# A change to a kernel

A Trainium2 kernel in raw Bass. Each change is traced through the code before it is run; then its result is given, and at the end why.

## The inputs

From the reference program:

~~~python
kernel_name = 'mk_decoder_postln_d1_seqx_r8_ba1f30'
~~~

The reference program's inputs, by name, type and shape:

~~~text
x: float32 [32, 64, 512]
ctx_4096: float32 [32, 64, 512]
L0_attn_q_codes: int32 [512, 4096]
L0_attn_q_scales: float32 [4, 4096]
L0_attn_k_codes: int32 [512, 1024]
L0_attn_k_scales: float32 [4, 1024]
L0_attn_v_codes: int32 [512, 1024]
L0_attn_v_scales: float32 [4, 1024]
L0_attn_o_codes: int32 [4096, 512]
L0_attn_o_scales: float32 [32, 512]
L0_ffn_Wg: float32 [1376, 512]
L0_ffn_Wu: float32 [1376, 512]
L0_ffn_Wd: float32 [512, 1376]
L0_ffn_ag: float32 [1376]
L0_ffn_au: float32 [1376]
L0_ffn_ad: float32 [512]
~~~

## The kernel

This version passes the check below. Parts that the changes do not touch are left out, as marked.

~~~python
import numpy as np
from contextlib import ExitStack
import concourse.bass as bass
from concourse import mybir
F32 = mybir.dt.float32
F16 = mybir.dt.float16
BF16 = mybir.dt.bfloat16
I32 = mybir.dt.int32
ALU = mybir.AluOpType
ACT = mybir.ActivationFunctionType
AX = mybir.AxisListType
P = 128
BATCH, SEQ, HID = 32, 64, 512
NH, NKV, HD = 32, 8, 128
REP = NH // NKV
TOK = BATCH * SEQ
TILES = TOK // P
KC = HID // P
QKV = (REP + 2) * HD
ROT = (REP + 1) * HD
GROUP_W = KC * QKV + REP * HID
CHUNK = 640
NCHUNK = GROUP_W // CHUNK
UNITS = NKV * TILES
STEP = 4
XB = STEP * P
INTER = 1376
IC = -(-INTER // P)
ILAST = INTER - (IC - 1) * P
FFN_W = 2 * KC * INTER + IC * HID
FCH = UNITS // STEP - TILES // STEP
WSCALE = 64.0
EPS = 1e-5
def in_range(n, lo, hi):
    return not isinstance(n, int) or lo <= n < hi
def last(end, step):
    return end - step + 1
def above(n, count):
    return not isinstance(n, int) or count > 0
def attention(nc, keep, x_nat, x_t, w_codes, w_scales, cos_d, sin_d, mask_d, ident_d, ffn_d):
    acc, xth, xtl, ffn_w, ident = keep["acc"], keep["xth"], keep["xtl"], keep["ffn_w"], keep["ident"]
    with ExitStack() as ctx:
        def sb(name, shape, dt):
            return ctx.enter_context(nc.sbuf_tensor(name, shape, dt))
        def pb(name, cols):
            return ctx.enter_context(nc.psum_tensor(name, [P, cols], F32))
        def sem(name):
            return ctx.enter_context(nc.semaphore(name))
# ... lines 49 to 55 left out
        cos = sb("cos", [P, ROT], F32)
        sin = sb("sin", [P, ROT], F32)
        mask32 = sb("mask32", [P, SEQ], F32)
        mask = sb("mask", [P, REP * SEQ], BF16)
        identb = sb("identb", [P, P], BF16)
# ... lines 61 to 84 left out
        const_in = sem("const_in")
        xt_in = [sem("xt_in0"), sem("xt_in1")]
        x_in = sem("x_in")
        chunk_in = [sem("chunk_in0"), sem("chunk_in1")]
        ffn_in = sem("ffn_in")
        consts = sem("consts")
        xth_ready, xtl_ready = sem("xth_ready"), sem("xtl_ready")
        w32_ready, wh_ready, wl_ready = sem("w32_ready"), sem("wh_ready"), sem("wl_ready")
# ... lines 93 to 103 left out
        def wcol(n, at):
            return (n // TILES) % 2 * GROUP_W + at
        def by_sequence(tile):
            return tile.rearrange("p (h b q) -> p b h q", h=REP, b=2)
# ... lines 108 to 111 left out
        def _(sp):
            def load_chunk(c, buf):
                if above(c, c - 1):
                    sp.wait_ge(w32_ready, c - 1)
                sp.dma_start(codes[:, buf, :], w_codes[bass.ds(c, 1), :, :].rearrange("a p f -> p (a f)")
                             ).then_inc(chunk_in[buf], 16)
                sp.dma_start(scales[:, buf, :], w_scales[bass.ds(c, 1), :].to_broadcast([P, CHUNK])
                             ).then_inc(chunk_in[buf], 16)
            load_chunk(0, 0)
            load_chunk(1, 1)
            for dst, src in ((cos, cos_d), (sin, sin_d), (mask32, mask_d), (ident, ident_d)):
                sp.dma_start(dst[:], src).then_inc(const_in, 16)
            sp.dma_start(acc[:], x_nat.rearrange("t p f -> p t f")).then_inc(x_in, 16)
            with sp.Fori(2, last(NKV * NCHUNK, 2), 2) as c:
                load_chunk(c, 0)
                load_chunk(c + 1, 1)
        @block.gpsimd
        def _(pool):
            def load_x(i):
                if i >= 2:
                    pool.wait_ge(xtl_ready, i - 1)
                pool.dma_start(xt32[:, i % 2], x_t[:, :, i * XB:(i + 1) * XB].rearrange("k p c -> p k c")
                               ).then_inc(xt_in[i % 2], 16)
            load_x(0)
            load_x(1)
            def slot(n, par, load_ffn):
                if load_ffn is not None:
                    if above(n, load_ffn):
                        pool.wait_ge(ffn_ready, load_ffn)
                    pool.dma_start(ffn32[:], ffn_d[bass.ds(load_ffn, 1), :, :].rearrange("a p f -> p (a f)")
                                   ).then_inc(ffn_in, 16)
                if in_range(n, 1, UNITS + 1):
                    pool.wait_ge(inv_ready, n)
                    if above(n, n - 1):
                        pool.wait_ge(p_t, n - 1)
                    nc.gpsimd.tensor_tensor(
                        probn[:], prob[:],
                        inv[:, 1 - par, :].unsqueeze(2).to_broadcast([P, REP, SEQ]),
                        ALU.mult).then_inc(prob_ready, 1)
                if in_range(n, 0, UNITS):
                    pool.wait_ge(rot_parts, 2 * n + 2)
                    if above(n, n):
                        pool.wait_ge(qk_t, n)
                    nc.gpsimd.tensor_tensor(rot[:], rot_c[:], rot_s[:], ALU.add).then_inc(rotated, 1)
            def body(n0, ffn):
                for j in range(STEP):
                    slot(n0 + j, j % 2, n0 // STEP if ffn and j == 0 else None)
            for j in range(STEP):
                slot(j, j % 2, 0 if j == 0 else None)
                if j + 2 < TOK // XB:
                    load_x(j + 2)
            with pool.Fori(STEP, last(UNITS - TILES, STEP), STEP) as n0:
                body(n0, True)
            with pool.Fori(UNITS - TILES, last(UNITS, STEP), STEP) as n0:
                body(n0, False)
            slot(UNITS, 0, None)
        @block.scalar
        def _(act):
            act.wait_ge(const_in, 64)
            nc.scalar.activation(identb[:], ident[:], ACT.Copy)
            nc.scalar.activation(mask[:].rearrange("p (h k) -> p h k", h=REP),
                                 mask32[:].unsqueeze(1).to_broadcast([P, REP, SEQ]), ACT.Copy).then_inc(consts, 1)
            def chunk_high(c, buf):
                act.wait_ge(w32_ready, c + 1)
                nc.scalar.activation(wh[:, bass.ds(c % (2 * NCHUNK) * CHUNK, CHUNK)], w32[:, buf, :],
                                     ACT.Copy, scale=WSCALE).then_inc(wh_ready, 1)
            def x_high(i):
                act.wait_ge(xt_in[i % 2], 16 * (i // 2 + 1))
                nc.scalar.activation(xth[:, :, i * XB:(i + 1) * XB], xt32[:, i % 2], ACT.Copy).then_inc(xth_ready, 1)
            for c in range(NCHUNK):
                chunk_high(c, c % 2)
                if c == 0:
                    x_high(0)
            def slot(n, par, chunk, buf):
                if in_range(n, 1, UNITS + 1):
                    act.wait_ge(qk_t, n)
                    nc.scalar.activation(qkh[:], ps_qk[:, 0:ROT], ACT.Copy).then_inc(qkh_ready, 1)
                    act.wait_ge(max_ready, n)
                    if above(n, n - 1):
                        act.wait_ge(prob_ready, n - 1)
                    for h in range(REP):
                        e = nc.scalar.activation(prob[:, h, :], ps_s[:, h * SEQ:(h + 1) * SEQ], ACT.Exp,
                                                 bias=negmax[:, 1 - par, h:h + 1],
                                                 accum_out=sums[:, 1 - par, h:h + 1])
                    e.then_inc(exp_ready, 1)
                if chunk is not None:
                    chunk_high(chunk, buf)
                if in_range(n, 1, UNITS + 1):
                    act.wait_ge(p_t, n)
                    if above(n, n - 1):
                        act.wait_ge(pv_done, n - 1)
                    nc.scalar.activation(pth[:], ps_p, ACT.Copy).then_inc(pth_ready, 1)
                if in_range(n, 0, UNITS):
                    act.wait_ge(rot_parts, 2 * n + 2)
                    if above(n, n - 1):
                        act.wait_ge(pv_done, n - 1)
                    nc.scalar.activation(vh[:, par, :], ps_qkv[:, ROT:QKV], ACT.Copy,
                                         scale=1.0 / WSCALE).then_inc(vh_ready, 1)
                if in_range(n, 1, UNITS + 1):
                    act.wait_ge(pv_done, n)
                    nc.scalar.activation(by_sequence(oth[:, 1 - par, :]), ps_o_view, ACT.Copy).then_inc(oth_ready, 1)
# ... lines 213 to 228 left out
        def _(dve):
# ... lines 230 to 253 left out
            def slot(n, par, chunk, buf, final=False):
# ... lines 255 to 281 left out
                if final:
                    tile_statistics(nc, acc, keep["stats"], (n + 2 * TILES - 3) % TILES)
                if in_range(n, 0, UNITS):
                    dve.wait_ge(qkv_done, n + 1)
                    if above(n, n):
                        dve.wait_ge(rotated, n)
                    nc.vector.tensor_tensor(rot_c[:], ps_qkv[:, 0:ROT], cos[:], ALU.mult).then_inc(rot_parts, 1)
                    src = ps_qkv[:, 0:ROT].rearrange("p (i two) -> p two i", two=2)
                    dst = rot_s[:].rearrange("p (i two) -> p two i", two=2)
# ... lines 291 to 307 left out
            def body(n0, chunks):
                for j in range(STEP):
                    slot(n0 + j, j % 2, n0 // 2 + NCHUNK + j // 2 if chunks and j % 2 == 0 else None, j // 2,
                         not chunks)
# ... lines 312 to 320 left out
                slot(n, n % 2, None, 0, True)
        @block.tensor
        def _(pe):
            pe.wait_ge(consts, 1)
            def slot(n, par):
                first = isinstance(n, int) and n == 0
                def qkv(chunks):
# ... lines 328 to 403 left out
                if in_range(n, 0, UNITS):
                    pe.wait_ge(rotated, n + 1)
                    if above(n, n):
                        pe.wait_ge(qkl_ready, n)
                    for h in range(REP):
                        pair = ps_qk[:, h // 2 * 2 * P:(h // 2 + 1) * 2 * P]
                        nc.tensor.transpose(pair.rearrange("p (b h q) -> p h b q", b=2, h=2)[:, h % 2],
                                            rot[:, h * P:(h + 1) * P], ident[:])
                    nc.tensor.transpose(ps_qk[:, REP * P:ROT], rot[:, REP * P:ROT], ident[:]).then_inc(qk_t, 1)
            for n in range(STEP):
                slot(n, n % 2)
# ... lines 415 to 420 left out
def tile_statistics(nc, acc, stats, t):
    return nc.vector.bn_stats(stats[:, bass.ds(t, 1), :].rearrange("p a f -> p (a f)"),
                              acc[:, bass.ds(t, 1), :].rearrange("p a f -> p (a f)"))
# ... lines 424 to 441 left out
def normalise(nc, out, tile, meanvar, rstd, t):
    mean = meanvar[:, bass.ds(t, 1), 0:1].rearrange("p a f -> p (a f)")
    return nc.vector.tensor_scalar(out, tile, mean, rstd[:, bass.ds(t, 1)], ALU.subtract, ALU.mult)
def cross_attention(nc, keep, ctx_nat, ctx_t):
    acc, ident = keep["acc"], keep["ident"]
    SCALE = float(SEQ) ** -0.5
    VC = SEQ + 1
    FILLS = 7
    with ExitStack() as ctx:
        def sb(name, shape, dt):
            return ctx.enter_context(nc.sbuf_tensor(name, shape, dt))
        def pb(name, cols, dt=F32):
            return ctx.enter_context(nc.psum_tensor(name, [P, cols], dt))
        def sem(name):
            return ctx.enter_context(nc.semaphore(name))
        stats = keep["stats"]
        meanvar = sb("meanvar1", [P, TILES, 2], F32)
        work = sb("work1", [P, 4, TILES], F32)
        rstd = sb("rstd1", [P, TILES], F32)
        identh = sb("identh", [P, P], F16)
        ct32 = sb("ct32", [P, 2, TOK], F32)
        vth = sb("vth", [P, KC, BATCH, VC], F16)
        vtl = sb("vtl", [P, KC, BATCH, SEQ], F16)
        ctx32 = sb("ctx32", [P, 2, HID], F32)
        q_pair = sb("q_pair", [P, 4, HID], F16)
        k_pair = sb("k_pair", [P, 4, HID], F16)
        q_high = sb("q_high", [P, 4, HID], F16)
        k_low = sb("k_low", [P, 4, HID], F16)
        negmax = sb("negmax1", [P, 2, KC], F32)
        negmax_parts = sb("negmax_parts", [P, 2, KC, 2], F16)
        e32 = sb("e32", [P, 2, HID], F32)
# ... lines 473 to 481 left out
        stat = sem("stat1")
        root = sem("root1")
        ct_in = [sem("ct_in0"), sem("ct_in1")]
        vth_ready, vtl_ready = sem("vth_ready"), sem("vtl_ready")
        ctx_in = [sem("ctx_in0"), sem("ctx_in1")]
        fills = sem("fills")
        ident_ready = sem("ident_ready")
        x1_ready = sem("x1_ready")
        high_ready, low_ready = sem("high_ready"), sem("low_ready")
        smax_done, max_ready, parts_ready, parts_t, row_ready = (
            sem("smax_done"), sem("max_ready1"), sem("parts_ready"), sem("parts_t"), sem("row_ready"))
        s_done, exp_ready, ph_ready, pl_ready = sem("s_done"), sem("exp_ready1"), sem("ph_ready"), sem("pl_ready")
        pv_done, inv_ready, un_ready, un_t, x_added = (
            sem("pv_done1"), sem("inv_ready1"), sem("un_ready"), sem("un_t"), sem("x_added"))
        def mine(b):
            return slice(0, SEQ) if b % 2 == 0 else slice(SEQ, P)
        def other(b):
            return slice(SEQ, P) if b % 2 == 0 else slice(0, SEQ)
        block = ctx.enter_context(nc.Block())
        def run(eng, slot, first, end):
            for s in range(first, 4):
                slot(s, s % 4)
            with eng.Fori(4, last(BATCH - 4, 4), 4) as s0:
                for j in range(4):
                    slot(s0 + j, j)
            for s in range(BATCH - 4, end):
                slot(s, s % 4)
        @block.sync
        def _(sp):
            def load_t(k):
                if k >= 2:
                    sp.wait_ge(vtl_ready, k - 1)
                sp.dma_start(ct32[:, k % 2, :], ctx_t[k, :, :]).then_inc(ct_in[k % 2], 16)
            def load(t, buf):
                if above(t, 2 * t - 2):
                    sp.wait_ge(low_ready, 2 * t - 2)
                sp.dma_start(ctx32[:, buf, :], ctx_nat[bass.ds(t, 1), :, :].rearrange("a p f -> p (a f)")
                             ).then_inc(ctx_in[buf], 16)
            load(0, 0)
            load(1, 1)
            for k in range(KC):
                load_t(k)
            with sp.Fori(2, last(TILES, 2), 2) as t:
                load(t, 0)
                load(t + 1, 1)
        @block.gpsimd
        def _(pool):
            filled = 0
            for what, value in [(q_high[:], 0.0), (k_low[:], 0.0), (vth[:, :, :, SEQ:VC], 1.0)] + [
                    (q_high[other(i).start:other(i).start + 2, i, :], 1.0) for i in range(4)]:
                if filled:
                    pool.wait_ge(fills, filled)
                nc.gpsimd.memset(what, value).then_inc(fills, 1)
                filled += 1
            def slot(s, j):
                if in_range(s, 2, BATCH + 2):
                    for mc in range(KC):
                        pool.wait_ge(ph_ready, (s - 2) * KC + mc + 1)
                        nc.gpsimd.tensor_tensor(pl[:, j % 2, mc, :], e32[:, mc % 2, :], ph[:, j % 2, mc, :],
                                                ALU.subtract).then_inc(pl_ready, 1)
            run(pool, slot, 0, BATCH + 2)
        @block.scalar
        def _(act):
            nc.scalar.activation(identh[:], ident[:], ACT.Copy).then_inc(ident_ready, 1)
            act.wait_ge(stat, TILES + 1)
            nc.scalar.activation(work[:, 1, :], work[:, 0, :], ACT.Sqrt).then_inc(root, 1)
            def prepare(b, j, part):
                if part == 0:
                    act.wait_ge(x1_ready, b // 2 + 1)
                    if above(b, KC * (b - 3)):
                        act.wait_ge(s_done, KC * (b - 3))
                    nc.scalar.activation(q_pair[mine(j), j, :], acc[mine(j), bass.ds(b // 2, 1), :]
                                         .rearrange("p a f -> p (a f)"), ACT.Copy).then_inc(high_ready, 1)
                else:
                    act.wait_ge(ctx_in[j // 2], b // 4 * 16 + 16)
                    nc.scalar.activation(k_pair[mine(j), j, :], ctx32[mine(j), j // 2, :],
                                         ACT.Copy).then_inc(high_ready, 1)
            def ctx_high(k):
                act.wait_ge(ct_in[k % 2], 16 * (k // 2 + 1))
                nc.scalar.activation(vth[:, k, :, 0:SEQ], ct32[:, k % 2, :].rearrange("p (b c) -> p b c", b=BATCH),
                                     ACT.Copy).then_inc(vth_ready, 1)
            prepare(0, 0, 0)
            prepare(0, 0, 1)
            def slot(s, j):
                for mc in range(KC):
                    if mc < 2 and in_range(s, 0, BATCH - 1):
                        prepare(s + 1, (j + 1) % 4, mc)
                    if in_range(s, 2, BATCH + 2):
                        c = (s - 2) * KC + mc
                        act.wait_ge(s_done, c + 1)
                        if above(c, c - 1):
                            act.wait_ge(pl_ready, c - 1)
                        nc.scalar.activation(e32[:, mc % 2, :], ps_e[mc % 2][:], ACT.Exp,
                                             scale=SCALE).then_inc(exp_ready, 1)
                        if mc == 0 and above(s, s - 3):
                            act.wait_ge(pv_done, s - 3)
                        act.wait_ge(exp_ready, c + 1)
                        nc.scalar.activation(ph[:, j % 2, mc, :], e32[:, mc % 2, :], ACT.Copy).then_inc(ph_ready, 1)
                if isinstance(s, int) and s < 2:
                    ctx_high(2 * s)
                    ctx_high(2 * s + 1)
            run(act, slot, 0, BATCH + 2)
        @block.vector
        def _(dve):
            done = norm_variance(nc, dve, stats, meanvar, work, stat, 0)
            dve.wait_ge(root, 1)
            norm_rstd(nc, dve, rstd, work, stat, done)
            def norm(t):
                tile = acc[:, bass.ds(t, 1), :].rearrange("p a f -> p (a f)")
                normalise(nc, tile, tile, meanvar, rstd, t).then_inc(x1_ready, 1)
            norm(0)
            norm(1)
            dve.wait_ge(fills, FILLS)
            def prepare(b, j, part):
                if part == 0:
                    dve.wait_ge(high_ready, 2 * b + 1)
                    dve.wait_ge(x1_ready, b // 2 + 1)
                    nc.vector.tensor_tensor(q_pair[other(j), j, :], acc[mine(j), bass.ds(b // 2, 1), :]
                                            .rearrange("p a f -> p (a f)"), q_pair[mine(j), j, :], ALU.subtract)
                elif part == 1:
                    nc.vector.tensor_copy(q_high[mine(j), j, :], q_pair[mine(j), j, :])
                    dve.wait_ge(high_ready, 2 * b + 2)
                    nc.vector.tensor_copy(k_pair[other(j), j, :], k_pair[mine(j), j, :])
                else:
                    nc.vector.tensor_tensor(k_low[mine(j), j, :], ctx32[mine(j), j // 2, :],
                                            k_pair[mine(j), j, :], ALU.subtract).then_inc(low_ready, 1)
            def ctx_low(k):
                dve.wait_ge(vth_ready, k + 1)
                nc.vector.tensor_tensor(vtl[:, k, :, :], ct32[:, k % 2, :].rearrange("p (b c) -> p b c", b=BATCH),
                                        vth[:, k, :, 0:SEQ], ALU.subtract).then_inc(vtl_ready, 1)
            for part in range(3):
                prepare(0, 0, part)
            def slot(s, j):
# ... lines 615 to 625 left out
                                                negate=True).then_inc(max_ready, 1)
                    if mc > 0 and in_range(s, 0, BATCH - 1):
                        prepare(s + 1, (j + 1) % 4, mc - 1)
                if isinstance(s, int) and s < 2:
                    ctx_low(2 * s)
                    ctx_low(2 * s + 1)
                if in_range(s, 0, BATCH):
                    dve.wait_ge(max_ready, KC * (s + 1))
                    if above(s, s - 1):
# ... lines 635 to 654 left out
                                            ALU.mult).then_inc(un_ready, 1)
                if j % 2 == 1 and in_range(s, 5, BATCH + 5):
                    tile_statistics(nc, acc, stats, (s - 5) // 2)
            run(dve, slot, 0, BATCH + 4)
        @block.tensor
        def _(pe):
            pe.wait_ge(fills, FILLS)
            pe.wait_ge(ident_ready, 1)
            def attend(s, j, n):
                if not in_range(s, 3, BATCH + 3):
                    return
                b3 = (j - 3) % 4
                if n == 0:
                    pe.wait_ge(pl_ready, KC * (s - 2))
                    if isinstance(s, int) and s == 3:
                        pe.wait_ge(vtl_ready, KC)
                    if above(s, s - 4):
                        pe.wait_ge(un_ready, s - 4)
                out = ps_v[b3 % 2]
# ... lines 674 to 684 left out
            def slot(s, j):
                if in_range(s, 1, BATCH + 1):
                    pe.wait_ge(parts_ready, 2 * s)
                    if above(s, s - 1):
                        pe.wait_ge(row_ready, s - 1)
                    for n in range(KC):
                        m = nc.tensor.transpose(ps_n[0:2, n * P:(n + 1) * P],
                                                negmax_parts[:, (j - 1) % 2, n, :], identh[:])
                    m.then_inc(parts_t, 1)
                for mc in range(KC):
                    cols = slice(mc * P, (mc + 1) * P)
                    if in_range(s, 2, BATCH + 2):
                        i = (j - 2) % 4
                        if mc == 0:
                            pe.wait_ge(row_ready, s - 1)
                        c = (s - 2) * KC + mc
                        if above(c, c - 1):
                            pe.wait_ge(exp_ready, c - 1)
                        nc.tensor.matmul(ps_e[mc % 2][:], q_pair[:, i, cols], k_pair[:, i, :], start=True, stop=False)
                        nc.tensor.matmul(ps_e[mc % 2][:], q_high[:, i, cols], k_low[:, i, :], start=False,
                                         stop=True).then_inc(s_done, 1)
                    if in_range(s, 0, BATCH):
                        if mc == 0:
                            pe.wait_ge(low_ready, s + 1)
                        c = s * KC + mc
                        if above(c, c - 1):
                            pe.wait_ge(max_ready, c - 1)
                        nc.tensor.matmul(ps_s[mc % 2][:], k_pair[:, j, cols], q_pair[:, j, :], start=True,
                                         stop=True).then_inc(smax_done, 1)
                    if mc == 1:
                        attend(s, j, 0)
                        attend(s, j, 1)
                        if j % 2 == 1 and in_range(s, 5, BATCH + 5):
                            t = (s - 5) // 2
                            pe.wait_ge(un_ready, s - 3)
                            if above(s, t):
                                pe.wait_ge(x_added, t)
                            for n in range(KC):
                                m = nc.tensor.transpose(ps_x[:, n * P:(n + 1) * P],
                                                        un[:, ((j - 5) % 4) // 2, n, :], ident[:])
                            m.then_inc(un_t, 1)
                attend(s, j, 2)
                attend(s, j, 3)
            run(pe, slot, 0, BATCH + 4)
def feed_forward(nc, keep, ag_d, au_d, ad_d, out_d):
    acc, xth, xtl, ffn_w, ident = keep["acc"], keep["xth"], keep["xtl"], keep["ffn_w"], keep["ident"]
    GT = 4
    GROUPS = TILES // GT
    GTOK = GT * P
    T_AT = {3 + 2 * i: i for i in range(GT)}
# ... lines 735 to 737 left out
    with ExitStack() as ctx:
        def sb(name, shape, dt):
            return ctx.enter_context(nc.sbuf_tensor(name, shape, dt))
        def sem(name):
            return ctx.enter_context(nc.semaphore(name))
        stats = keep["stats"]
        meanvar = sb("meanvar2", [P, TILES, 2], F32)
        work = sb("work2", [P, 4, TILES], F32)
        rstd = sb("rstd2", [P, TILES], F32)
# ... lines 747 to 758 left out
        staged = sb("staged", [P, 2, HID], F32)
        banks = [ctx.enter_context(nc.psum_tensor(f"ps_c{i}", [P, 512], F32)) for i in range(8)]
        ps_g, ps_u, ps_t, ps_d = banks[0:2], banks[2], banks[3], banks[4:8]
# ... lines 762 to 769 left out
        def rows(ic):
            return P if ic < IC - 1 else ILAST
        def tile_of(t):
            return acc[:, bass.ds(t, 1), :].rearrange("p a f -> p (a f)")
        @block.sync
        def _(sp):
            with nc.allow_non_contiguous_dma("one column per chunk"):
                for v, src in ((ag, ag_d), (au, au_d)):
                    sp.dma_start(v[:, 0:IC - 1], src[0:(IC - 1) * P].rearrange("(c p) -> p c", p=P)
                                 ).then_inc(small_in, 16)
                    sp.dma_start(v[0:ILAST, IC - 1:IC], src[(IC - 1) * P:INTER].rearrange("(p c) -> p c", c=1)
                                 ).then_inc(small_in, 16)
            sp.dma_start(ad[:], ad_d.rearrange("(a f) -> a f", a=1).to_broadcast([P, HID])).then_inc(small_in, 16)
            with sp.Fori(0, TILES, 1) as t:
                sp.wait_ge(x3_ready, t + 1)
                sp.dma_start(out_d[bass.ds(t, 1), :, :].rearrange("a p f -> p (a f)"), tile_of(t)
                             ).then_inc(out_sent, 16)
            sp.wait_ge(out_sent, 16 * TILES)
        @block.scalar
        def _(act):
            act.wait_ge(stat, TILES + 1)
            nc.scalar.activation(work[:, 1, :], work[:, 0, :], ACT.Sqrt).then_inc(root, 1)
            def high(t):
                act.wait_ge(x2_t, t + 1)
                nc.scalar.activation(xth[:, :, bass.ds(t * P, P)], ps_t[:].rearrange("p (k c) -> p k c", k=KC),
                                     ACT.Copy).then_inc(x2h_ready, 1)
            def root_of(g):
                act.wait_ge(stat3, 10 * g + GT + 1)
                nc.scalar.activation(work3[:, 1, :], work3[:, 0, :], ACT.Sqrt).then_inc(root3, 1)
            def group(g, finish, prepare):
                for ic in range(IC):
                    r, par = rows(ic), ic % 2
                    u = g * IC + ic
                    act.wait_ge(gu_done, u + 1)
                    nc.scalar.activation(gate[0:r, par, :], ps_g[par][0:r, :], ACT.Silu,
                                         scale=ag[0:r, ic:ic + 1]).then_inc(gate_ready, 1)
                    act.wait_ge(h32_ready, u + 1)
                    nc.scalar.activation(hh[0:r, par, :], h32[0:r, par, :], ACT.Copy).then_inc(hh_ready, 1)
                    if prepare and ic in T_AT:
                        high((g + 1) * GT + T_AT[ic])
                    if finish and ic == GT + 1:
                        root_of(g - 1)
            for t in range(GT):
                high(t)
            act.wait_ge(small_in, 80)
            group(0, False, True)
            with act.Fori(1, GROUPS - 1, 1) as g:
                group(g, True, True)
            group(GROUPS - 1, True, False)
            root_of(GROUPS - 1)
        @block.vector
        def _(dve):
            n = norm_variance(nc, dve, stats, meanvar, work, stat, 0)
            dve.wait_ge(root, 1)
            norm_rstd(nc, dve, rstd, work, stat, n)
            def norm(t, j):
                if above(t, t - 1):
                    dve.wait_ge(x2_t, t - 1)
                normalise(nc, staged[:, j, :], tile_of(t), meanvar, rstd, t).then_inc(x2_ready, 1)
                normalise(nc, tile_of(t), tile_of(t), meanvar, rstd, t)
            def low(t):
                dve.wait_ge(x2h_ready, t + 1)
                nc.vector.tensor_tensor(xtl[:, :, bass.ds(t * P, P)], ps_t[:].rearrange("p (k c) -> p k c", k=KC),
                                        xth[:, :, bass.ds(t * P, P)], ALU.subtract).then_inc(x2l_ready, 1)
            def scaled(g):
                dve.wait_ge(down_done, g + 1)
                for tt in range(GT):
                    nc.vector.tensor_tensor(y[:, tt, :], ps_d[tt][:], ad[:], ALU.mult).then_inc(y_ready, 1)
            def added(g, tt):
                t = g * GT + tt
# ... lines 840 to 845 left out
            def deviation(g):
                dve.wait_ge(root3, g + 1)
                norm_rstd(nc, dve, rstd3, work3, stat3, 10 * g + GT + 1)
            def send(g, tt):
                t = g * GT + tt
                normalise(nc, tile_of(t), tile_of(t), meanvar3, rstd3, tt).then_inc(x3_ready, 1)
            def group(g, finish, prepare):
                if finish:
                    scaled(g - 1)
                for ic in range(IC):
                    r, par = rows(ic), ic % 2
                    u = g * IC + ic
                    if finish and 1 <= ic <= GT:
                        dve.wait_ge(y_added, (g - 1) * GT + ic)
                    if finish and ic == GT + 1:
                        dve.wait_ge(y_stats, g * GT)
                    dve.wait_ge(gate_ready, u + 1)
                    nc.vector.scalar_tensor_tensor(h32[0:r, par, :], ps_u[0:r, :], au[0:r, ic:ic + 1],
                                                   gate[0:r, par, :], ALU.mult, ALU.mult).then_inc(h32_ready, 1)
                    dve.wait_ge(hh_ready, u + 1)
                    nc.vector.tensor_tensor(hl[0:r, par, :], h32[0:r, par, :], hh[0:r, par, :],
                                            ALU.subtract).then_inc(hl_ready, 1)
                    if prepare:
                        if ic in T_AT:
                            low((g + 1) * GT + T_AT[ic])
                        if ic + 2 in T_AT:
                            norm((g + 1) * GT + T_AT[ic + 2], T_AT[ic + 2] % 2)
                    if finish:
                        if ic < GT:
                            added(g - 1, ic)
                        if 1 <= ic <= GT:
                            measured(g - 1, ic - 1)
                        if ic == GT + 1:
                            variance(g - 1)
                        if ic == GT + 2:
                            deviation(g - 1)
                        if GT + 3 <= ic < 2 * GT + 3:
                            send(g - 1, ic - GT - 3)
            norm(0, 0)
            for t in range(1, GT):
                norm(t, t % 2)
                low(t - 1)
            low(GT - 1)
            dve.wait_ge(small_in, 80)
            group(0, False, True)
            with dve.Fori(1, GROUPS - 1, 1) as g:
# ... lines 892 to 902 left out
                send(GROUPS - 1, tt)
        @block.tensor
        def _(pe):
            def transpose(t, j):
                pe.wait_ge(x2_ready, t + 1)
                if above(t, t):
                    pe.wait_ge(x2l_ready, t)
                for k in range(KC):
                    m = nc.tensor.transpose(ps_t[:, k * P:(k + 1) * P], staged[:, j, k * P:(k + 1) * P], ident[:])
                m.then_inc(x2_t, 1)
            def down(g, ic):
                r, par = rows(ic), ic % 2
                pe.wait_ge(hl_ready, g * IC + ic + 1)
                for tt in range(GT):
                    if ic == 0 and above(g, GT * (g - 1) + tt + 1):
                        pe.wait_ge(y_ready, GT * (g - 1) + tt + 1)
                    c = slice(tt * P, (tt + 1) * P)
                    nc.tensor.matmul(ps_d[tt][:], hh[0:r, par, c], w_down[0:r, ic, :], start=(ic == 0), stop=False)
                    m = nc.tensor.matmul(ps_d[tt][:], hl[0:r, par, c], w_down[0:r, ic, :], start=False,
                                         stop=(ic == IC - 1))
                if ic == IC - 1:
                    m.then_inc(down_done, 1)
            def project(g, ic, out, w):
                r = rows(ic)
                c = slice(ic * P, ic * P + r)
                for k in range(KC):
                    nc.tensor.matmul(out[0:r, :], w[:, k, c], xth[:, k, bass.ds(g * GTOK, GTOK)],
                                     start=(k == 0), stop=False)
                    m = nc.tensor.matmul(out[0:r, :], w[:, k, c], xtl[:, k, bass.ds(g * GTOK, GTOK)],
                                         start=False, stop=(k == KC - 1))
                return m
            def group(g, prepare):
                pe.wait_ge(x2l_ready, GT * (g + 1))
                for ic in range(IC):
                    u = g * IC + ic
                    if prepare and ic in T_AT:
                        transpose((g + 1) * GT + T_AT[ic], T_AT[ic] % 2)
                    free = u - 1 if ic >= 2 else u - ic
                    if above(g, free):
                        pe.wait_ge(gate_ready, free)
                    project(g, ic, ps_g[ic % 2], w_gate)
                    if above(g, u):
                        pe.wait_ge(h32_ready, u)
                    project(g, ic, ps_u, w_up).then_inc(gu_done, 1)
                    if ic >= 1:
                        down(g, ic - 1)
                down(g, IC - 1)
            for t in range(GT):
                transpose(t, t % 2)
            group(0, True)
            with pe.Fori(1, GROUPS - 1, 1) as g:
                group(g, True)
            group(GROUPS - 1, False)
def decoder_layer(nc, x_nat, x_t, ctx_nat, ctx_t, w_codes, w_scales, ffn_d, ag_d, au_d, ad_d,
                  cos_d, sin_d, mask_d, ident_d, out_d):
    with ExitStack() as ctx:
        def sb(name, shape, dt):
            return ctx.enter_context(nc.sbuf_tensor(name, shape, dt))
        keep = {
            "acc": sb("acc", [P, TILES, HID], F32),
            "xth": sb("xth", [P, KC, TOK], F16),
            "xtl": sb("xtl", [P, KC, TOK], F16),
            "ffn_w": sb("ffn_w", [P, FCH * CHUNK], F16),
            "ident": sb("ident", [P, P], F32),
            "stats": sb("stats", [P, TILES, 6], F32),
        }
        attention(nc, keep, x_nat, x_t, w_codes, w_scales, cos_d, sin_d, mask_d, ident_d, ffn_d)
        cross_attention(nc, keep, ctx_nat, ctx_t)
        feed_forward(nc, keep, ag_d, au_d, ad_d, out_d)
# ... lines 972 to 1000 left out
def kernel(x, ctx_4096, L0_attn_q_codes, L0_attn_q_scales, L0_attn_k_codes, L0_attn_k_scales,
# ... lines 1002 to 1008 left out
    cos, sin = rotary_tables()
# ... lines 1010 to 1022 left out
    for name, v in host.items():
        v = np.ascontiguousarray(v)
        arrays[f"in_{name}"] = v
        args[name] = nc.dram_tensor(f"in_{name}", v.shape, mybir.dt.from_np(v.dtype), kind="ExternalInput").ap()
    args["out_d"] = nc.dram_tensor("out_0", (TILES, P, HID), F32, kind="ExternalOutput").ap()
# ... lines 1028 to 1031 left out
~~~

## The check

Each version is built for the chip and then run in the instruction-level simulator with its race detector on. The run must end, and the outputs must be finite and agree with the reference within bounds. A version can fail by a data race, a semaphore race, a deadlock, NaN or inf, wrong values, a read of memory that it has not written, or a refusal by the build. The simulator fills memory that was never written with NaN and refuses most reads of bytes that still belong to an earlier tile.

## Change 1, to the kernel above

~~~diff
--- before.py
+++ after.py
@@ -33,6 +33,10 @@
 EPS = 1e-5
 def in_range(n, lo, hi):
     return not isinstance(n, int) or lo <= n < hi
+def mine(b):
+    return slice(0, SEQ) if b % 2 == 0 else slice(SEQ, P)
+def other(b):
+    return slice(SEQ, P) if b % 2 == 0 else slice(0, SEQ)
 def last(end, step):
     return end - step + 1
 def above(n, count):
@@ -85,6 +89,7 @@
         const_in = sem("const_in")
         xt_in = [sem("xt_in0"), sem("xt_in1")]
         x_in = sem("x_in")
+        fills = sem("fills")
         chunk_in = [sem("chunk_in0"), sem("chunk_in1")]
         ffn_in = sem("ffn_in")
         consts = sem("consts")
@@ -117,12 +122,13 @@
                              ).then_inc(chunk_in[buf], 16)
                 sp.dma_start(scales[:, buf, :], w_scales[bass.ds(c, 1), :].to_broadcast([P, CHUNK])
                              ).then_inc(chunk_in[buf], 16)
-            load_chunk(0, 0)
-            load_chunk(1, 1)
-            for dst, src in ((cos, cos_d), (sin, sin_d), (mask32, mask_d), (ident, ident_d)):
-                sp.dma_start(dst[:], src).then_inc(const_in, 16)
+            for c in range(NCHUNK + 2):
+                load_chunk(c, c % 2)
+                if c == NCHUNK // 2:
+                    for dst, src in ((cos, cos_d), (sin, sin_d), (mask32, mask_d), (ident, ident_d)):
+                        sp.dma_start(dst[:], src).then_inc(const_in, 16)
             sp.dma_start(acc[:], x_nat.rearrange("t p f -> p t f")).then_inc(x_in, 16)
-            with sp.Fori(2, last(NKV * NCHUNK, 2), 2) as c:
+            with sp.Fori(NCHUNK + 2, last(NKV * NCHUNK, 2), 2) as c:
                 load_chunk(c, 0)
                 load_chunk(c + 1, 1)
         @block.gpsimd
@@ -133,7 +139,6 @@
                 pool.dma_start(xt32[:, i % 2], x_t[:, :, i * XB:(i + 1) * XB].rearrange("k p c -> p k c")
                                ).then_inc(xt_in[i % 2], 16)
             load_x(0)
-            load_x(1)
             def slot(n, par, load_ffn):
                 if load_ffn is not None:
                     if above(n, load_ffn):
@@ -156,6 +161,16 @@
             def body(n0, ffn):
                 for j in range(STEP):
                     slot(n0 + j, j % 2, n0 // STEP if ffn and j == 0 else None)
+            q_high, k_low = keep["q_high"], keep["k_low"]
+            filled = 0
+            for what, value in [(q_high[:], 0.0), (k_low[:], 0.0)] + [
+                    (q_high[other(i).start:other(i).start + 2, i, :], 1.0) for i in range(4)]:
+                if filled:
+                    pool.wait_ge(fills, filled)
+                nc.gpsimd.memset(what, value).then_inc(fills, 1)
+                filled += 1
+            pool.wait_ge(w32_ready, NCHUNK)
+            load_x(1)
             for j in range(STEP):
                 slot(j, j % 2, 0 if j == 0 else None)
                 if j + 2 < TOK // XB:
@@ -167,10 +182,6 @@
             slot(UNITS, 0, None)
         @block.scalar
         def _(act):
-            act.wait_ge(const_in, 64)
-            nc.scalar.activation(identb[:], ident[:], ACT.Copy)
-            nc.scalar.activation(mask[:].rearrange("p (h k) -> p h k", h=REP),
-                                 mask32[:].unsqueeze(1).to_broadcast([P, REP, SEQ]), ACT.Copy).then_inc(consts, 1)
             def chunk_high(c, buf):
                 act.wait_ge(w32_ready, c + 1)
                 nc.scalar.activation(wh[:, bass.ds(c % (2 * NCHUNK) * CHUNK, CHUNK)], w32[:, buf, :],
@@ -182,6 +193,10 @@
                 chunk_high(c, c % 2)
                 if c == 0:
                     x_high(0)
+            act.wait_ge(const_in, 64)
+            nc.scalar.activation(identb[:], ident[:], ACT.Copy)
+            nc.scalar.activation(mask[:].rearrange("p (h k) -> p h k", h=REP),
+                                 mask32[:].unsqueeze(1).to_broadcast([P, REP, SEQ]), ACT.Copy).then_inc(consts, 1)
             def slot(n, par, chunk, buf):
                 if in_range(n, 1, UNITS + 1):
                     act.wait_ge(qk_t, n)
@@ -282,6 +297,8 @@
                 if final:
                     tile_statistics(nc, acc, keep["stats"], (n + 2 * TILES - 3) % TILES)
                 if in_range(n, 0, UNITS):
+                    if isinstance(n, int) and n == 0:
+                        dve.wait_ge(const_in, 64)
                     dve.wait_ge(qkv_done, n + 1)
                     if above(n, n):
                         dve.wait_ge(rotated, n)
@@ -321,7 +338,6 @@
                 slot(n, n % 2, None, 0, True)
         @block.tensor
         def _(pe):
-            pe.wait_ge(consts, 1)
             def slot(n, par):
                 first = isinstance(n, int) and n == 0
                 def qkv(chunks):
@@ -405,6 +421,8 @@
                     pe.wait_ge(rotated, n + 1)
                     if above(n, n):
                         pe.wait_ge(qkl_ready, n)
+                    if first:
+                        pe.wait_ge(consts, 1)
                     for h in range(REP):
                         pair = ps_qk[:, h // 2 * 2 * P:(h // 2 + 1) * 2 * P]
                         nc.tensor.transpose(pair.rearrange("p (b h q) -> p h b q", b=2, h=2)[:, h % 2],
@@ -446,7 +464,6 @@
     acc, ident = keep["acc"], keep["ident"]
     SCALE = float(SEQ) ** -0.5
     VC = SEQ + 1
-    FILLS = 7
     with ExitStack() as ctx:
         def sb(name, shape, dt):
             return ctx.enter_context(nc.sbuf_tensor(name, shape, dt))
@@ -465,8 +482,7 @@
         ctx32 = sb("ctx32", [P, 2, HID], F32)
         q_pair = sb("q_pair", [P, 4, HID], F16)
         k_pair = sb("k_pair", [P, 4, HID], F16)
-        q_high = sb("q_high", [P, 4, HID], F16)
-        k_low = sb("k_low", [P, 4, HID], F16)
+        q_high, k_low = keep["q_high"], keep["k_low"]
         negmax = sb("negmax1", [P, 2, KC], F32)
         negmax_parts = sb("negmax_parts", [P, 2, KC, 2], F16)
         e32 = sb("e32", [P, 2, HID], F32)
@@ -482,21 +498,17 @@
         stat = sem("stat1")
         root = sem("root1")
         ct_in = [sem("ct_in0"), sem("ct_in1")]
-        vth_ready, vtl_ready = sem("vth_ready"), sem("vtl_ready")
+        vth_ready, vtl_ready = sem("vth_ready"), [sem(f"vtl_ready{k}") for k in range(KC)]
         ctx_in = [sem("ctx_in0"), sem("ctx_in1")]
-        fills = sem("fills")
+        ones_ready = sem("ones_ready")
         ident_ready = sem("ident_ready")
         x1_ready = sem("x1_ready")
-        high_ready, low_ready = sem("high_ready"), sem("low_ready")
+        high_ready, low_ready, k_low_ready = sem("high_ready"), sem("low_ready"), sem("k_low_ready")
         smax_done, max_ready, parts_ready, parts_t, row_ready = (
             sem("smax_done"), sem("max_ready1"), sem("parts_ready"), sem("parts_t"), sem("row_ready"))
         s_done, exp_ready, ph_ready, pl_ready = sem("s_done"), sem("exp_ready1"), sem("ph_ready"), sem("pl_ready")
         pv_done, inv_ready, un_ready, un_t, x_added = (
             sem("pv_done1"), sem("inv_ready1"), sem("un_ready"), sem("un_t"), sem("x_added"))
-        def mine(b):
-            return slice(0, SEQ) if b % 2 == 0 else slice(SEQ, P)
-        def other(b):
-            return slice(SEQ, P) if b % 2 == 0 else slice(0, SEQ)
         block = ctx.enter_context(nc.Block())
         def run(eng, slot, first, end):
             for s in range(first, 4):
@@ -510,11 +522,11 @@
         def _(sp):
             def load_t(k):
                 if k >= 2:
-                    sp.wait_ge(vtl_ready, k - 1)
+                    sp.wait_ge(vtl_ready[k - 2], 1)
                 sp.dma_start(ct32[:, k % 2, :], ctx_t[k, :, :]).then_inc(ct_in[k % 2], 16)
             def load(t, buf):
                 if above(t, 2 * t - 2):
-                    sp.wait_ge(low_ready, 2 * t - 2)
+                    sp.wait_ge(k_low_ready, 2 * t - 2)
                 sp.dma_start(ctx32[:, buf, :], ctx_nat[bass.ds(t, 1), :, :].rearrange("a p f -> p (a f)")
                              ).then_inc(ctx_in[buf], 16)
             load(0, 0)
@@ -526,19 +538,34 @@
                 load(t + 1, 1)
         @block.gpsimd
         def _(pool):
-            filled = 0
-            for what, value in [(q_high[:], 0.0), (k_low[:], 0.0), (vth[:, :, :, SEQ:VC], 1.0)] + [
-                    (q_high[other(i).start:other(i).start + 2, i, :], 1.0) for i in range(4)]:
-                if filled:
-                    pool.wait_ge(fills, filled)
-                nc.gpsimd.memset(what, value).then_inc(fills, 1)
-                filled += 1
+            nc.gpsimd.memset(vth[:, :, :, SEQ:VC], 1.0).then_inc(ones_ready, 1)
+            def prepare(b, j):
+                pool.wait_ge(high_ready, 2 * b + 2)
+                nc.gpsimd.tensor_tensor(k_low[mine(j), j, :], ctx32[mine(j), j // 2, :],
+                                        k_pair[mine(j), j, :], ALU.subtract).then_inc(k_low_ready, 1)
+                pool.wait_ge(k_low_ready, b + 1)
+            pool.wait_ge(ones_ready, 1)
+            prepare(0, 0)
+            def ctx_low(k):
+                pool.wait_ge(vth_ready, k + 1)
+                nc.gpsimd.tensor_tensor(vtl[:, k, :, :], ct32[:, k % 2, :].rearrange("p (b c) -> p b c", b=BATCH),
+                                        vth[:, k, :, 0:SEQ], ALU.subtract).then_inc(vtl_ready[k], 1)
             def slot(s, j):
                 if in_range(s, 2, BATCH + 2):
                     for mc in range(KC):
                         pool.wait_ge(ph_ready, (s - 2) * KC + mc + 1)
                         nc.gpsimd.tensor_tensor(pl[:, j % 2, mc, :], e32[:, mc % 2, :], ph[:, j % 2, mc, :],
                                                 ALU.subtract).then_inc(pl_ready, 1)
+                        if mc == 1 and in_range(s, 0, BATCH - 1):
+                            pool.wait_ge(pl_ready, (s - 2) * KC + 2)
+                            prepare(s + 1, (j + 1) % 4)
+                elif in_range(s, 0, BATCH - 1):
+                    prepare(s + 1, (j + 1) % 4)
+                if isinstance(s, int) and s < 2:
+                    ctx_low(s + 1)
+                    if s == 1:
+                        ctx_low(3)
+                    pool.wait_ge(vtl_ready[1 if s == 0 else 3], 1)
             run(pool, slot, 0, BATCH + 2)
         @block.scalar
         def _(act):
@@ -591,7 +618,6 @@
                 normalise(nc, tile, tile, meanvar, rstd, t).then_inc(x1_ready, 1)
             norm(0)
             norm(1)
-            dve.wait_ge(fills, FILLS)
             def prepare(b, j, part):
                 if part == 0:
                     dve.wait_ge(high_ready, 2 * b + 1)
@@ -600,15 +626,9 @@
                                             .rearrange("p a f -> p (a f)"), q_pair[mine(j), j, :], ALU.subtract)
                 elif part == 1:
                     nc.vector.tensor_copy(q_high[mine(j), j, :], q_pair[mine(j), j, :])
+                else:
                     dve.wait_ge(high_ready, 2 * b + 2)
-                    nc.vector.tensor_copy(k_pair[other(j), j, :], k_pair[mine(j), j, :])
-                else:
-                    nc.vector.tensor_tensor(k_low[mine(j), j, :], ctx32[mine(j), j // 2, :],
-                                            k_pair[mine(j), j, :], ALU.subtract).then_inc(low_ready, 1)
-            def ctx_low(k):
-                dve.wait_ge(vth_ready, k + 1)
-                nc.vector.tensor_tensor(vtl[:, k, :, :], ct32[:, k % 2, :].rearrange("p (b c) -> p b c", b=BATCH),
-                                        vth[:, k, :, 0:SEQ], ALU.subtract).then_inc(vtl_ready, 1)
+                    nc.vector.tensor_copy(k_pair[other(j), j, :], k_pair[mine(j), j, :]).then_inc(low_ready, 1)
             for part in range(3):
                 prepare(0, 0, part)
             def slot(s, j):
@@ -626,9 +646,6 @@
                                                 negate=True).then_inc(max_ready, 1)
                     if mc > 0 and in_range(s, 0, BATCH - 1):
                         prepare(s + 1, (j + 1) % 4, mc - 1)
-                if isinstance(s, int) and s < 2:
-                    ctx_low(2 * s)
-                    ctx_low(2 * s + 1)
                 if in_range(s, 0, BATCH):
                     dve.wait_ge(max_ready, KC * (s + 1))
                     if above(s, s - 1):
@@ -655,10 +672,14 @@
                                             ALU.mult).then_inc(un_ready, 1)
                 if j % 2 == 1 and in_range(s, 5, BATCH + 5):
                     tile_statistics(nc, acc, stats, (s - 5) // 2)
+                if isinstance(s, int) and s == 0:
+                    dve.wait_ge(vth_ready, 1)
+                    nc.vector.tensor_tensor(vtl[:, 0, :, :], ct32[:, 0, :].rearrange("p (b c) -> p b c", b=BATCH),
+                                            vth[:, 0, :, 0:SEQ], ALU.subtract).then_inc(vtl_ready[0], 1)
             run(dve, slot, 0, BATCH + 4)
         @block.tensor
         def _(pe):
-            pe.wait_ge(fills, FILLS)
+            pe.wait_ge(ones_ready, 1)
             pe.wait_ge(ident_ready, 1)
             def attend(s, j, n):
                 if not in_range(s, 3, BATCH + 3):
@@ -667,7 +688,8 @@
                 if n == 0:
                     pe.wait_ge(pl_ready, KC * (s - 2))
                     if isinstance(s, int) and s == 3:
-                        pe.wait_ge(vtl_ready, KC)
+                        for k in range(KC):
+                            pe.wait_ge(vtl_ready[k], 1)
                     if above(s, s - 4):
                         pe.wait_ge(un_ready, s - 4)
                 out = ps_v[b3 % 2]
@@ -697,6 +719,7 @@
                         i = (j - 2) % 4
                         if mc == 0:
                             pe.wait_ge(row_ready, s - 1)
+                            pe.wait_ge(k_low_ready, s - 1)
                         c = (s - 2) * KC + mc
                         if above(c, c - 1):
                             pe.wait_ge(exp_ready, c - 1)
@@ -789,9 +812,9 @@
         def _(act):
             act.wait_ge(stat, TILES + 1)
             nc.scalar.activation(work[:, 1, :], work[:, 0, :], ACT.Sqrt).then_inc(root, 1)
-            def high(t):
+            def high(t, bank=ps_t):
                 act.wait_ge(x2_t, t + 1)
-                nc.scalar.activation(xth[:, :, bass.ds(t * P, P)], ps_t[:].rearrange("p (k c) -> p k c", k=KC),
+                nc.scalar.activation(xth[:, :, bass.ds(t * P, P)], bank[:].rearrange("p (k c) -> p k c", k=KC),
                                      ACT.Copy).then_inc(x2h_ready, 1)
             def root_of(g):
                 act.wait_ge(stat3, 10 * g + GT + 1)
@@ -810,7 +833,7 @@
                     if finish and ic == GT + 1:
                         root_of(g - 1)
             for t in range(GT):
-                high(t)
+                high(t, ps_d[t])
             act.wait_ge(small_in, 80)
             group(0, False, True)
             with act.Fori(1, GROUPS - 1, 1) as g:
@@ -822,14 +845,16 @@
             n = norm_variance(nc, dve, stats, meanvar, work, stat, 0)
             dve.wait_ge(root, 1)
             norm_rstd(nc, dve, rstd, work, stat, n)
-            def norm(t, j):
+            def norm_staged(t, j):
                 if above(t, t - 1):
                     dve.wait_ge(x2_t, t - 1)
                 normalise(nc, staged[:, j, :], tile_of(t), meanvar, rstd, t).then_inc(x2_ready, 1)
+            def norm(t, j):
+                norm_staged(t, j)
                 normalise(nc, tile_of(t), tile_of(t), meanvar, rstd, t)
-            def low(t):
+            def low(t, bank=ps_t):
                 dve.wait_ge(x2h_ready, t + 1)
-                nc.vector.tensor_tensor(xtl[:, :, bass.ds(t * P, P)], ps_t[:].rearrange("p (k c) -> p k c", k=KC),
+                nc.vector.tensor_tensor(xtl[:, :, bass.ds(t * P, P)], bank[:].rearrange("p (k c) -> p k c", k=KC),
                                         xth[:, :, bass.ds(t * P, P)], ALU.subtract).then_inc(x2l_ready, 1)
             def scaled(g):
                 dve.wait_ge(down_done, g + 1)
@@ -881,11 +906,13 @@
                             deviation(g - 1)
                         if GT + 3 <= ic < 2 * GT + 3:
                             send(g - 1, ic - GT - 3)
-            norm(0, 0)
+            norm_staged(0, 0)
             for t in range(1, GT):
-                norm(t, t % 2)
-                low(t - 1)
-            low(GT - 1)
+                norm_staged(t, t % 2)
+                low(t - 1, ps_d[t - 1])
+            low(GT - 1, ps_d[GT - 1])
+            for t in range(GT):
+                normalise(nc, tile_of(t), tile_of(t), meanvar, rstd, t)
             dve.wait_ge(small_in, 80)
             group(0, False, True)
             with dve.Fori(1, GROUPS - 1, 1) as g:
@@ -903,12 +930,12 @@
                 send(GROUPS - 1, tt)
         @block.tensor
         def _(pe):
-            def transpose(t, j):
+            def transpose(t, j, bank=ps_t):
                 pe.wait_ge(x2_ready, t + 1)
-                if above(t, t):
+                if bank is ps_t:
                     pe.wait_ge(x2l_ready, t)
                 for k in range(KC):
-                    m = nc.tensor.transpose(ps_t[:, k * P:(k + 1) * P], staged[:, j, k * P:(k + 1) * P], ident[:])
+                    m = nc.tensor.transpose(bank[:, k * P:(k + 1) * P], staged[:, j, k * P:(k + 1) * P], ident[:])
                 m.then_inc(x2_t, 1)
             def down(g, ic):
                 r, par = rows(ic), ic % 2
@@ -948,7 +975,7 @@
                         down(g, ic - 1)
                 down(g, IC - 1)
             for t in range(GT):
-                transpose(t, t % 2)
+                transpose(t, t % 2, ps_d[t])
             group(0, True)
             with pe.Fori(1, GROUPS - 1, 1) as g:
                 group(g, True)
@@ -965,6 +992,8 @@
             "ffn_w": sb("ffn_w", [P, FCH * CHUNK], F16),
             "ident": sb("ident", [P, P], F32),
             "stats": sb("stats", [P, TILES, 6], F32),
+            "q_high": sb("q_high", [P, 4, HID], F16),
+            "k_low": sb("k_low", [P, 4, HID], F16),
         }
         attention(nc, keep, x_nat, x_t, w_codes, w_scales, cos_d, sin_d, mask_d, ident_d, ffn_d)
         cross_attention(nc, keep, ctx_nat, ctx_t)
~~~

### Trace

1. The diff, in order.
   - `mine`, `other` become module functions.
   - Attention gets its own `fills` semaphore.
   - SP: chunks 0..9 are unrolled, the constant DMAs move behind chunk 4, and the loop starts at NCHUNK + 2.
   - Pool: memsets of `q_high` and `k_low` come in; `load_x(1)` moves behind `w32_ready >= NCHUNK`.
   - ACT: `identb` and `mask` move behind the eight `chunk_high`. DVE: `const_in` wait at n == 0. PE: `consts` wait moves to the first transposes.
   - Cross attention: `fills` is replaced by `ones_ready`, `vtl_ready` becomes four semaphores, `k_low_ready` is new; `k_low` and `vtl` 1..3 move to Pool, `vtl` 0 to the end of DVE slot 0; PE gains `k_low_ready`.
   - Feed forward: the first four transposes use `ps_d[t]`; the in-place normalise is deferred.
   - `keep` gets `q_high` and `k_low`.

2. Sizes. QKV = 768, so GROUP_W = 4·768 + 4·512 = 5120 and NCHUNK = 8. UNITS = 128, FCH = 28. SP's loop starts at 10, an even number, and `last(64, 2)` is 63, so c runs 10, 12, .., 62 with buffers 0 and 1. Chunks 8 and 9 come from the unrolled part; none is lost or doubled.

3. Can SP, Pool and ACT block each other at the start? Chunk 4 waits `w32_ready >= 3`, chunk 9 waits 8. ACT's `chunk_high(7)` waits 8, and only then `const_in` 64. Pool waits `w32_ready >= 8` before `load_x(1)`. The danger would be DVE needing x block 1 before dequantising chunk 7. DVE's prologue is left out, but the original ACT runs all eight `chunk_high` with only `x_high(0)` among them. A DVE `x_low(1)` placed before chunk 7 would need `x_high(1)`, which ACT issues only after `chunk_high(7)`; the passing version would already hang. Block 1 is therefore not needed early, and `load_x(1)` is issued before Pool's slot 0. `load_x(2)` still waits `xtl_ready >= 1`. No cycle.

4. Who reads the constants before they land? Formerly PE's opening `consts` wait covered DVE through `qkv_done`. Now DVE waits `const_in` 64 at n = 0 before `cos`, and the four DMAs sum to exactly 64. PE waits `consts` before the first use of `ident`; the scores work, which uses `mask` and `identb`, and the probability work start at n = 1, later in PE's queue. The body of `qkv` is left out; it runs on weights and x.

5. The memsets. There are six: each but the first waits for its predecessors, so the ones in rows 64:66 or 0:2 follow the zero fill. Nobody waits for the sixth. Is it ordered with cross attention? The blocks are separated: the cross block at once DMAs `ct32` onto space that attention frees and reads `ident` without a wait, so the block's end must complete all engines. `ffn_ready` also ends at 28 with Pool waiting for at most 27. Closed by the block boundary.

6. Space. The two tensors add 4·512·2·2 = 8192 bytes per partition during attention and feed forward. Attention's declarations are partly left out (lines 49 to 55 and 61 to 84), so its total cannot be formed; printed sizes and estimates leave a modest margin. This stays a residual risk.

7. Cross attention, `k_low` on Pool. For batch b, Pool waits `high_ready >= 2b+2`, after ACT has read `ctx32` under `ctx_in` and written `k_pair[mine]`. Overwriting slot j needs batch b−4's matmuls done: ACT's part 0 waits `s_done >= KC*(b-3)`, exactly batches 0..b−4, ahead of that increment. PE at s = 2 waits `k_low_ready >= 1`, at s = 10 waits 9 for batch 8, at s = 33 waits 32. Each matches b+1.

8. `k_pair` now has a Pool reader. ACT's rewrite for b+4 waits `s_done >= KC*(b+1)`, and those matmuls waited for `k_low_ready >= b+1`. `ctx32` is refilled for t after `k_low_ready >= 2t-2`, so batches 2t−4 and 2t−3 are finished. DVE no longer reads `ctx32`. `low_ready` now rides on the copy to `k_pair[other]`, behind DVE's `q_pair` and `q_high` writes; the Trainium skill calls DVE strict FIFO, so PE's `low_ready >= s+1` covers all three. Pool writes only the `mine` rows of `k_low`, while the rows under `row_ready` belong to the other half.

9. Deadlock in Pool's slots?
   - Slot 0: prepare(1) needs `high_ready` 4; ACT reaches it, then issues `ctx_high(0)` and `ctx_high(1)`. Pool's `ctx_low(1)` needs `vth_ready` 2.
   - DVE ends slot 0 with `vtl` 0, freeing `load_t(2)`; Pool's `vtl_ready[1]` frees `load_t(3)`. Slot 1: prepare(2), then `ctx_low(2)` and `ctx_low(3)` with `vth_ready` 3 and 4.
   - Slot 2: prepare(3) sits after mc = 1's `pl`; ACT did prepare part 1 before that `ph`, so `high_ready` 8 is already due. ACT's exp at c = 3 wants `pl_ready` 2, issued before prepare(3).
   - The last prepare is s = 30, batch 31. In the loop s is 4..27, where every range holds.

   SP's tile t = 2 follows `load_t(3)` and is wanted only for batch 4, at s = 3. Nothing waits backwards.

10. Pool legality and visibility. `k_low` and `vtl` subtract fp16 from fp32 into fp16 in SBUF, like `pl`; no PSUM operand occurs. The Trainium skill warns that successive Pool instructions do not order its eight cores; here no Pool instruction reads what a previous one wrote on other partitions, and self-waits follow anyway. Per-chunk `vtl_ready` has one incrementing engine each, and PE at s = 3 waits for all four.

11. Feed forward. At t = 0..3, PE writes `ps_d[t]`, ACT reads after `x2_t >= t+1`, DVE after `x2h_ready >= t+1`: each bank is held by one engine at a time. `staged` reuse: norm_staged(2) waits `x2_t` 1, norm_staged(3) waits 2, norm_staged(4) waits 3. `group(0)` waits `x2l_ready >= 4` before any `down`, which opens with start=True, so leftovers in the banks are overwritten. Later transposes pass the default bank, so `bank is ps_t` holds and they wait `x2l_ready >= t`, t at least 4.

12. Is the deferred in-place normalise complete? Tiles 0..3 are rewritten after their staged copies, on the same queue, before `group(0)`; `added` for group 0 comes only in `group(1)`. Tiles from 4 on still use `norm`, which does both.

13. Weighing: no certain fault was found. The riskiest new access is Pool's write of `k_low` beside PE's reads, closed by `pe.wait_ge(k_low_ready, s - 1)` and the `s_done` wait before `high_ready`. Residual risks are attention's space total and left-out prologue lines. The forecast is a pass.

Verdict before the run: it passes the check (chance of passing: 84 in 100).

### Result

The version passed the check.

## Why change 1 passed

A near version failed with a data race:

~~~text
RaceCondition: Serialization hazard (Pool instruction with Q7 core 4 writing SBUF partitions 64-79 then Pool instruction with Q7 core 0 writing SBUF partitions 64-79): the earlier instruction is Pool instruction #300 and engine Pool is only synchronized with Pool instructions through #299 when the current instruction issues; two Q7 cores both reading, or both writing, the same 16 SBUF partitions at the same time can corrupt data and hang the Pool engine (seen on trn2 hardware). Make the Pool engine wait for the earlier instruction's completion before it issues the current one.
Earlier instruction:
[cut]
~~~

From that version to this one:

~~~diff
--- before.py
+++ after.py
@@ -544,4 +544,6 @@
                 nc.gpsimd.tensor_tensor(k_low[mine(j), j, :], ctx32[mine(j), j // 2, :],
                                         k_pair[mine(j), j, :], ALU.subtract).then_inc(k_low_ready, 1)
+                pool.wait_ge(k_low_ready, b + 1)
+            pool.wait_ge(ones_ready, 1)
             prepare(0, 0)
             def ctx_low(k):
@@ -556,4 +558,5 @@
                                                 ALU.subtract).then_inc(pl_ready, 1)
                         if mc == 1 and in_range(s, 0, BATCH - 1):
+                            pool.wait_ge(pl_ready, (s - 2) * KC + 2)
                             prepare(s + 1, (j + 1) % 4)
                 elif in_range(s, 0, BATCH - 1):
@@ -563,4 +566,5 @@
                     if s == 1:
                         ctx_low(3)
+                    pool.wait_ge(vtl_ready[1 if s == 0 else 3], 1)
             run(pool, slot, 0, BATCH + 2)
         @block.scalar
~~~

The riskiest place is Pool's new half-width work. `prepare` subtracts on `mine(j)`; for odd j the operand starts at partition 64, so core 0 serves 64-79. In a full-width Pool instruction core 4 serves those partitions. The rule comes from the message: two Q7 cores may not both read, or both write, the same 16 partitions at once, so Pool must wait for the earlier completion. Different bytes do not help.

The near version lacked four waits. Its message, core 4 then core 0 on 64-79, fits the full-width `vth` memset followed by `prepare(1, 1)`. That pair is likely, as the printed part of the message names no operands. `prepare(0, 0)` between them covers only 0-63, and `high_ready` does not prove the memset complete. `pool.wait_ge(ones_ready, 1)` now does.

Two other additions cover the same change of map elsewhere: `pool.wait_ge(k_low_ready, b + 1)` before the next full-width instruction, and `pool.wait_ge(pl_ready, (s - 2) * KC + 2)` before `prepare` in a `pl` slot. The `vtl_ready` wait after `ctx_low` completes that full-width work before the next slot, whose first Pool instruction keeps the map: `prepare(2, 2)` starts at 0 and `pl` is full width. Removing each alone was not run.

In the passing kernel before the change, `pool.wait_ge(fills, filled)` separated the memsets starting at 64 or 0; its later printed cross-attention Pool work was full width.

On a chip. No chip run of this version is shown, and a pass in the simulator leaves that open.

The trace in hindsight. Step 10 comes nearest: it cites the missing order between Pool's cores, but tests only stale reads ("no Pool instruction reads what a previous one wrote") and passes the self-waits with "follow anyway". The changed partition start, 0 against 64, is never tested, so the waits that decide the case go unexplained. Step 13 accordingly names Pool's write of `k_low` beside PE's reads as the riskiest access, where the near version failed between two Pool instructions. Steps 7 to 9 soundly close the slot reuse and the cycles. Step 6's "modest margin" is a guess without a total; the pass settles that the build fits. Steps 3 and 4 rest partly on left-out DVE and PE lines, step 8's "other half" on left-out writes under `row_ready`, and step 5's block boundary on an inference; the pass shows no failure there in the simulator.

To carry over. When a change gives Pool a compute instruction starting at partition 64 beside full-width ones, check that Pool waits for completion at every switch between the two, even where the bytes differ.
